# A change to a kernel

A Trainium2 kernel in raw Bass. Each change is traced through the code before it is run; then its result is given, and at the end why.

## The inputs

From the reference program:

~~~python
kernel_name = 'mk_conv_preact_d2_conv_nchw64_r2_44e20b'
~~~

The reference program's inputs, by name, type and shape:

~~~text
x: float32 [2, 32, 48, 48]
L0_conv_W1: float32 [16, 32]
L0_conv_b1: float32 [16]
L0_conv_a1: float32 [1]
L0_conv_W2: float32 [16, 32]
L0_conv_b2: float32 [16]
L0_conv_a2: float32 [1]
L0_conv_Wa: float32 [32, 32]
L0_conv_ba: float32 [32]
L0_conv_aa: float32 [1]
L0_conv_Wd: float32 [32, 32, 3, 3]
L0_conv_bd: float32 [32]
~~~

## The kernel

This version passes the check below. Parts that the changes do not touch are left out, as marked.

~~~python
from contextlib import ExitStack
import concourse.bass as bass
import concourse.mybir as mybir
import numpy as np
F32 = mybir.dt.float32
F32R = mybir.dt.float32r
ALU = mybir.AluOpType
ACT = mybir.ActivationFunctionType
AX = mybir.AxisListType
B, C, H, W = 2, 32, 48, 48
CR = C // 2
Q = H * W
HL, WL = H // 2, W // 2
L = HL * WL
HALF = L // 2
ROWS = 8
CHUNK = ROWS * W
NCH = Q // CHUNK
# ... lines 19 to 23 left out
TPC = 3
JW = W // TPC
NT = B * NCH * TPC
NG = B * NCH
# ... lines 28 to 30 left out
KP = WL + 1
PT = (HL + 2) * KP + 2
KROWS = 5
KB = 5
KEYS = [KROWS * KP] * 4 + [(HL - 4 * KROWS) * KP]
ZT = [1, 2, 3, 4, 5, 0]
TURNED = ["z1", "z2", "z3", "z4", "z5", "z0"]
P0, P1, P2, P3, P4, P5, PAIR0 = 0, 3, 6, 9, 12, 15, (18, 21)
DOWN0, UP5 = 24, 27
COLS = 30
NTILES = 34
SLOT = [P0, P1, P2, P3, P4, P5]
SUMS = {"pair0": 0, "z1": 3, "pair2": 6, "z2": 7, "z3": 12, "pair4": 15, "z4": 16, "z5": 21, "z0": 24}
SUMS_EVERY = {"pair0": 1, "z1": 1, "pair2": 2, "z2": 2, "z3": 1, "pair4": 2, "z4": 2, "z5": 1, "z0": 1}
NSUMS = 27
FLUSH = KB * (NG - LAG) + 1
# ... lines 47 to 50 left out
PLANE = ROWS * GP
# ... lines 52 to 54 left out
BLOCKS = NCH + 2
TILE = ROWS * JW
SLOTS = TPC + 2
BLOCK = SLOTS * TILE
NEAR = 3
SHIFTS = [(0, 3), (-1, 3), (1, 2)]
IM2COL = len(SHIFTS) + 3
EMPTIES = {"mean": "dve", "bias_2": "dve", "bias_1": "dve", "bias_a": "dve", "conv2": "dve", "conv1": "dve", "emb": "dve", "ek": "act", "norm": "dve", "inorm": "dve", "zn": "act", "d1": "dve",
           "d2": "dve"}
BEFORE = [
    ("xs", 0, (0,)), ("mean", 0, (0,)), ("weights", 0, (0,)), ("bias_2", 0, (0,)), ("conv2", 0, (0, 1)),
    ("squares", 0, (0,)), ("bias_1", 0, (0,)), ("conv1", 0, (0, 1)), ("match", 0, (0,)), ("xs", 1, (0,)),
    ("conv1", 0, (2,)), ("match", 0, (1,)), ("conv1", 0, (3,)), ("match", 0, (2,)), ("conv1", 0, (4,)), ("match", 0, (3,)),
    ("conv1", 0, (5,)), ("match", 0, (4,)), ("norm", 0, (0,)), ("conv1", 0, (6,)), ("match", 0, (5,)),
# ... lines 69 to 85 stand in the diff
def stages(b, *names):
    return [(name, b, i) for name, n in names for i in range(n)]
def side_jobs():
    before = [(name, b, k) for name, b, parts in BEFORE for k in parts]
    starts = [(first + int(k * pace), name, b, k) for name, b, n, first, pace in SPREAD for k in range(n)]
    starts.sort(key=lambda job: job[0])
    gaps = {}
    for eng in ("pe", "act", "dve", "pool"):
        gaps[eng] = {}
        for at, name, b, k in starts:
            at += BEHIND_PE.get(eng, {}).get(name, 0)
            gaps[eng].setdefault(divmod(at, 3), []).append((name, b, k))
    behind = stages(1, ("stats", 6), ("deviation", 1), ("x1n", 3), ("zn", 3), ("d1", 2), ("d2", 2))
    return before, gaps, behind
def sums_done(b, name, jb):
    return NSUMS * b + SUMS[name] + SUMS_EVERY[name] * jb + 1
def program(nc, x, params, dct, x1_copy, out):
    before, gaps, behind = side_jobs()
    steps = TPC * NG + BEGIN
# ... lines 105 to 108 left out
    convs = [job for job in plan if job[0] in ("conv2", "conv1", "emb")]
    nfour = sum(name in EMPTIES for name, _, _ in before)
    nfour += sum(name in EMPTIES for (s, _), jobs in gaps["pe"].items() if s < FILL for name, _, _ in jobs)
    def emptied(n):
        eng = EMPTIES[plan[n][0]]
        return eng, sum(EMPTIES[name] == eng for name, _, _ in plan[:n + 1])
    with ExitStack() as ctx:
# ... lines 116 to 119 left out
        def sem(name):
            return ctx.enter_context(nc.semaphore(name))
        def sems(name, n=B):
            return [sem(f"{name}{i}") for i in range(n)]
# ... lines 124 to 129 left out
        lows = sb("lows", [128, 1])
# ... lines 131 to 152 left out
        nt = sb("nt", [128, NTILES, PT])
# ... lines 154 to 169 left out
        with ExitStack() as over:
# ... lines 171 to 175 left out
            mst = tmp("mst", [96, 2, HALF])
            mhi = tmp("mhi", [96, 2, HALF], F32R)
# ... lines 178 to 181 left out
            emb = tmp("emb", [128, HL * KP])
# ... lines 183 to 185 left out
        zn = sb("zn", [W, C, H])
# ... lines 187 to 194 left out
        s_par = sem("params_in")
        s_wdin = sem("output_weights_in")
        s_cos = sem("cos_in")
        s_cosl = sem("cos_split")
        s_d1h = sem("cosine_w_high")
        s_x4 = sems("x_in")
        s_xin = sems("residual_x_in")
        s_vh = sems("match_high_in", NCH)
        s_vl = sems("match_low_in", NCH)
        s_vr = sems("match_ninth_in", NCH)
        s_mhi = sems("match_rows_high")
        s_msp = sems("match_rows_split")
        s_b1 = sem("match_bias_in")
        s_wim = sems("ref_im2col_in")
        s_out = sem("stored")
        s_const = sem("constants")
        s_tiles = sem("tile_edges_zeroed")
        s_edge = sem("row_before_zeroed")
        s_blank = sem("shifted_tiles_zeroed")
        s_bd6 = sem("output_bias")
        dve_chain = sem("dve_chain")
        pool_chain = sem("pool_chain")
        s_comb = sem("quarters_to_channels")
# ... lines 218 to 222 left out
        s_smask = sem("signed_masks")
        s_sv = sems("squares_of_three_rows")
        s_sqp = sems("squares_pool")
        s_slant = sem("slanted")
        s_sign = sem("slope_signs")
        s_zero = sem("operands_zeroed")
        s_bd = sem("output_bias_in")
        s_apart = sems("odd_taps_zeroed")
        s_wd = sem("output_weights_signed")
        s_down0 = sems("row_after_shifted_in", TPC)
        s_up5 = sems("row_before_shifted_in", TPC)
# ... lines 234 to 237 left out
        s_mf = sem("misc_full")
        s_free = {"act": sem("misc_emptied_act"), "dve": sem("misc_emptied_dve")}
        s_mblk = sems("match_blocks")
        s_dup = sems("match_blocks_doubled")
        s_wimg = sems("ref_image")
# ... lines 243 to 245 left out
        s_sq = sems("squares")
# ... lines 247 to 250 left out
        s_sc = sem("scores")
        s_mx = sem("max")
        s_ex = sem("exp")
        s_rec = sem("inverse_sum")
        s_pn = sem("softmax")
# ... lines 256 to 261 stand in the diff
        s_fin = sem("taps_added")
        s_x1 = sems("x1_rows")
        s_var2 = sems("variance2")
        s_root2 = sems("inverse_root2")
        s_x1out = sems("x1_stored")
        s_xr = sems("residual_in")
        s_nb = sem("negative_constants")
# ... lines 269 to 276 left out
        def wait_emptied(eng, name, b, i):
            who, count = emptied(misc_no[name, b, i])
            eng.wait_ge(s_free[who], count)
        def group(eng, name, b, i):
            n = misc_no[name, b, i]
            eng.wait_ge(s_mf, n + 1)
            return bank(n)
        def strided(ap, start, *dims):
            return bass.AP(ap.tensor, ap.offset + start, [list(ap.ap[0])] + [list(d) for d in dims])
        def ninth(eng, n, low, t):
            at = match_rows_at(1 + SHIFTS[2][0], t + 2, 0)
            return eng.dma_start(F(vr[CR * n:CR * (n + 1), CHUNK * t:CHUNK * (t + 1)]),
                                 F(mimg[64 + low:64 + low + CR, at:at + CHUNK]))
        def patches_in(eng, images):
            for g in range(NCH):
                for landed in (s_vh[g], s_vl[g], s_vr[g]):
                    eng.wait_ge(landed, 48 * images)
        def place_free(eng):
            eng.wait_ge(s_mf, misc_no["ek", B - 1, 1] + 1)
            patches_in(eng, B)
            eng.wait_ge(s_wim[B - 1], 16 * IM2COL)
# ... lines 298 to 307 left out
        def tile_of(g, jb):
            t = g % NCH
            return SLOT[t] + jb
        def keys_at(tile, row, n, shift=0):
            at = (row + 1) * KP + 1 + shift
            return nt[:, tile, at:at + n]
        def queries(src, t, jb):
            at = CHUNK * t + TILE * jb
            return src[:, at:at + TILE]
        def match_rows_at(slot, blk, row):
            return BLOCK * blk + TILE * slot + JW * row
        def sums_bank(m):
            return (ps if m >= FLUSH and m // 2 % 2 else zt)[:, m % 2, :]
        def turned(bank, rows, column):
            wrap, plane = divmod(column, TPC)
            return strided(bank[0:rows, :], PLANE * plane + 1 + wrap, (GP, ROWS), (1, JW))
        def planes(bank, rows):
            return strided(bank[0:rows, :], 1, (PLANE, TPC), (GP, ROWS), (1, JW))
# ... lines 326 to 331 stand in the diff
                eng.wait_ge(s_ya, 2 * k + blk // 2 + 1)
            else:
                eng.wait_ge(s_yd, 3 * k + blk // 2 + 1)
        @block.sync
        def _(sp):
            def load_x(b, quarters):
                src = x[b].rearrange("c h w -> c (h w)")
                for r in quarters:
                    sp.dma_start(x4[b][C * r:C * (r + 1), :],
                                 src[:, QUARTER * r:QUARTER * (r + 1)]).then_inc(s_x4[b], 16)
            def im2col(image, at, row, size, full, last, cols, done):
                pitch = image.shape[1]
                for k, (dx, n) in enumerate(SHIFTS):
                    src = image[32 * k:32 * k + CR, at + dx:at + dx + size]
                    src = bass.AP(src.tensor, src.offset, [[pitch, CR], [row, n], [1, size]])
                    dst = full[3 * CR * k:3 * CR * k + n * CR, cols]
                    sp.dma_start(dst, src).then_inc(done, 16)
                at = at + 2 * row + SHIFTS[2][0]
                src = image[64:64 + CR, at:at + size]
                for n in range(3):
# ... lines 352 to 358 stand in the diff
            def match_patches(b, t):
                part = 1 if t + 2 < NEAR else 2
                sp.wait_ge(s_before[b], part)
                sp.wait_ge(s_after[b], part)
                if b:
                    sp.wait_ge(s_sc, TPC * (NCH * (b - 1) + t + 1))
                pitch = mimg.shape[1]
                for low, dst, done in ((0, vh, s_vh[t]), (CR, vl, s_vl[t])):
                    for k, (dx, n) in enumerate(SHIFTS):
                        src = F(mimg[32 * k + low:32 * k + low + CR, :])
                        src = bass.AP(src.tensor, src.offset + match_rows_at(1 + dx, t, 0), [[pitch, CR], [BLOCK, n], [1, CHUNK]])
                        sp.dma_start(F(dst[3 * CR * k:3 * CR * k + n * CR, CHUNK * t:CHUNK * (t + 1)]), src).then_inc(done, 16)
                if b:
                    for n, low in enumerate((0, 0, CR)):
                        ninth(sp, n, low, t).then_inc(s_vr[t], 16)
            def embedding(b):
                wait_emptied(sp, "emb", b, 1)
                if b:
                    sp.wait_ge(s_mf, misc_no["ek", b - 1, 1] + 1)
                for n in range(4):
                    size = HL // 4 * KP
                    for q in range(4):
                        sp.dma_start(emb[C * n:C * (n + 1), size * q:size * (q + 1)],
                                     emq[C * q:C * (q + 1), size * n:size * (n + 1)]).then_inc(s_emb[b], 16)
            def output_weights():
                sp.wait_ge(s_wdin, 1)
                for u in range(2):
                    for v in range(2):
                        for si in range(u + 1):
                            for sj in range(v + 1):
                                tap = 3 * (0 if si else u + 1) + (0 if sj else v + 1)
                                k, n = C * (2 * u + v), C * (2 * si + sj)
                                sp.dma_start(wdf[k:k + C, n:n + C],
                                             params[0:C, P_WD + C * tap:P_WD + C * (tap + 1)]).then_inc(s_wdin, 16)
            def row_after(b):
                for jb in range(TPC):
                    sp.wait_ge(s_pn, TPC * NCH * b + jb + 1)
                    if b:
                        sp.wait_ge(s_add, sums_done(b - 1, "z5", jb))
                    sp.dma_start(nt[0:128 - JW, DOWN0 + jb, :], nt[JW:128, P0 + jb, :]).then_inc(s_down0[jb], 16)
            def row_before(b):
                for jb in range(TPC):
                    sp.wait_ge(s_pn, TPC * (NCH * (b + 1) - 1) + jb + 1)
                    if b:
                        sp.wait_ge(s_add, sums_done(b - 1, "z0", jb))
                    sp.dma_start(nt[JW:128, UP5 + jb, :], nt[0:128 - JW, P5 + jb, :]).then_inc(s_up5[jb], 16)
            load_x(0, range(2))
            load_x(1, range(4))
            sp.dma_start(b1[:, :], bass.AP(params.tensor, params.offset + P_B1, [[0, 6], [NP, CR], [1, 2]])).then_inc(s_b1, 16)
            output_weights()
            for b in range(B):
                sp.dma_start(bd[x1_rows(b), :], params[64:64 + C, P_BD:P_BD + 2]).then_inc(s_bd, 16)
            for b in range(B):
# ... lines 412 to 425 stand in the diff
            row_before(0)
            row_after(1)
            match_patches(1, 3)
            embedding(1)
            match_patches(1, 4)
            match_patches(1, 5)
            for b in range(B):
                if b:
                    row_before(b)
                sp.wait_ge(s_x1[b], 2)
                sp.dma_start(x1_copy[b], x1(b)).then_inc(s_x1out[b], 16)
                sp.wait_ge(s_x1out[b], 16)
                place_free(sp)
                pairs = x1_copy[b].rearrange("(p t) (h w) -> t h p w", t=2, w=W)
                for t in range(2):
                    dst = xr[b][H * t:H * (t + 1), :].rearrange("h (p w) -> h p w", w=W)
                    sp.dma_start(dst, pairs[t]).then_inc(s_xr[b], 16)
            for b in range(B):
                for i in range(2):
                    wait_emptied(sp, "d2", b, i)
                    dst = out[b].rearrange("(g p t) k l -> g t k p l", g=2, t=2)
                    for t in range(2):
                        sp.dma_start(dst[i, t], res[b][H * t:H * (t + 1), CHUNK * i:CHUNK * (i + 1)]
                                     .rearrange("k (p l) -> k p l", l=W)).then_inc(s_out, 16)
            sp.wait_ge(s_out, 16 * 4 * B)
        @block.gpsimd
        def _(pool):
            chain = [0]
            def link(ins):
                chain[0] += 1
                ins.then_inc(pool_chain, 1)
                pool.wait_ge(pool_chain, chain[0])
            link(pool.memset(ident[:, :], 0.0))
# ... lines 459 to 461 left out
            link(pool.memset(mhalf[:, :], -0.5))
            for blk, row in ((0, 0), (BLOCKS - 1, ROWS - 1)):
                at = match_rows_at(1, blk, row)
                link(pool.memset(F(strided(mimg[:, :], at, (TILE, TPC), (1, JW))), 0.0))
            link(pool.memset(F(strided(mimg[32:64, :], match_rows_at(0, 0, 0), (BLOCK, BLOCKS), (JW, ROWS))), 0.0))
            at = match_rows_at(TPC + 1, 0, 0) + JW - 1
            pool.memset(F(strided(mimg[64:96, :], at, (BLOCK, BLOCKS), (JW, ROWS))), 0.0).then_inc(s_const, 2)
# ... lines 469 to 471 left out
            def shifted_tiles():
                pool.memset(nt[:, DOWN0:COLS, KP:PT - KP - 2], 0.0).then_inc(s_blank, 1)
# ... lines 474 to 476 left out
            def pooled(b, _):
                pool.wait_ge(s_x4[b], 16 * 4)
                v = x4[b][:, :].rearrange("p (i u j v) -> p i u j v", u=2, j=WL, v=2)
                if b:
                    pool.wait_ge(s_mf, misc_no["conv2", b - 1, 1] + 1)
                link(pool.tensor_tensor(pairs2.rearrange("p (i u j) -> p i u j", u=2, j=WL), v[:, :, :, :, 0],
                                        v[:, :, :, :, 1], ALU.add))
                v = pairs2.rearrange("p (i u j) -> p i u j", u=2, j=WL)
                pool.tensor_tensor(x2[:, :].rearrange("p (i j) -> p i j", j=WL), v[:, :, 0, :], v[:, :, 1, :],
                                   ALU.add).then_inc(s_x2[b], 1)
                pool.wait_ge(s_x2[b], 1)
            def inverse_root(m, half, var_ready, ready):
                pool.wait_ge(var_ready, 1)
                pool.tensor_tensor(m[:, 3:4], m[:, 1:2], half, ALU.pow).then_inc(ready, 1)
                pool.wait_ge(ready, 1)
            def mean(b, _):
# ... lines 493 to 499 stand in the diff
                src = wimg[32:64, 0:n]
                pool.tensor_tensor(sq[32:64, 1:1 + n], src, src, ALU.mult).then_inc(s_sqp[b], 1)
                pool.wait_ge(s_sqp[b], 1)
                pool.wait_ge(s_sq[b], 2)
                link(pool.tensor_tensor(sv, sq[0:96, 1:1 + L], sq[0:96, 1 + WL:1 + WL + L], ALU.add))
                pool.tensor_tensor(sv, sv, sq[0:96, 1 + 2 * WL:1 + 2 * WL + L], ALU.add).then_inc(s_sv[b], 1)
# ... lines 506 to 509 left out
                pool.tensor_tensor(wdf[:, :], wdf[:, :], sign[:, 2:3].to_broadcast([128, 128]), ALU.mult).then_inc(s_wd, 1)
            def inverse_norms(b, _):
                wait_emptied(pool, "norm", b, 0)
                pool.tensor_tensor(nrm[:, 6:12], nrm[:, 0:6], mhalf[0:96, 0:1].to_broadcast([96, 6]),
                                   ALU.pow).then_inc(s_inv[b], 1)
                pool.wait_ge(s_inv[b], 1)
# ... lines 516 to 531 stand in the diff
                pool.wait_ge(s_apart[b], 1)
            def total(b, name, jb, dst, to, one, row1, other, row2, rows):
                n = KP * rows - 1
                pool.tensor_tensor(nt[:, dst, (to + 1) * KP + 1:(to + 1) * KP + 1 + n],
                                   nt[:, one, (row1 + 1) * KP + 1:(row1 + 1) * KP + 1 + n],
# ... lines 537 to 547 stand in the diff
                        pool.wait_ge(s_up5[at], 16 * (b + 1))
                        total(b, "z0", at, PAIR0[b] + at, 0, PAIR0[b] + at, 0, UP5 + at, -1, HL)
            def row_sums(g, jb):
                b, t = g // NCH, g % NCH
                if t == 0:
                    return
                pool.wait_ge(s_pn, TPC * g + jb + 1)
                if t == 1:
                    total(b, "pair0", jb, PAIR0[b] + jb, -1, P0 + jb, -1, P1 + jb, 0, HL + 1)
                elif t == 2:
                    pool.wait_ge(s_down0[jb], 16 * (b + 1))
                    total(b, "z1", jb, P0 + jb, 0, PAIR0[b] + jb, -1, P2 + jb, 1, HL)
                elif t == 3:
                    if b and jb == 0:
                        pool.wait_ge(s_zt, KB * (NCH * (b - 1) + 5))
                        pool.memset(nt[:, P1:P5, 0:KP], 0.0).then_inc(s_edge, 1)
                        pool.wait_ge(s_edge, b)
                    total(b, "pair2", jb, P2 + jb, -1, P2 + jb, -1, P3 + jb, 0, HL + 1)
                    total(b, "z2", jb, P1 + jb, -1, P2 + jb, 0, P1 + jb, -1, HL)
                elif t == 4:
                    total(b, "z3", jb, P2 + jb, -1, P2 + jb, -1, P4 + jb, 1, HL)
                elif t == 5:
                    total(b, "pair4", jb, P4 + jb, -1, P4 + jb, -1, P5 + jb, 0, HL + 1)
                    total(b, "z4", jb, P3 + jb, -1, P4 + jb, 0, P3 + jb, -1, HL)
            def deviation(b, i):
                rows = x1_rows(b)
                inverse_root(mv2[rows, :], mhalf[rows, :], s_var2[b], s_root2[b])
            handlers = {"xs": pooled, "mean": mean, "squares": squares, "norm": inverse_norms, "residual": odd_taps, "deviation": deviation}
# ... lines 576 to 580 left out
            for s in range(steps):
                if s < NT:
                    row_sums(s // TPC, s % TPC)
                if s >= TPC * NCH and s // TPC % NCH == 0:
                    wrapped_sums(s // TPC // NCH - 1, s % TPC)
# ... lines 586 to 589 left out
        def _(pe):
# ... lines 591 to 605 left out
            def bias_2(b, _):
# ... lines 607 to 609 left out
            def bias_1(b, _):
# ... lines 611 to 613 left out
            def bias_a(b, _):
# ... lines 615 to 617 left out
            def conv2(b, i):
# ... lines 619 to 626 left out
            def conv1(b, i):
# ... lines 628 to 641 left out
            def embed_turned(b, i):
# ... lines 643 to 645 left out
                for k, blk in enumerate(range(4) if i == 0 else range(4, 5)):
                    n, at = KEYS[blk], KROWS * KP * blk
                    last = nc.tensor.matmul(o[0:n, 128 * k:128 * (k + 1)], emb[:, at:at + n], wdf[:, :], start=True,
                                            stop=True)
                last.then_inc(s_mf, 1)
            def norm(b, _):
                pe.wait_ge(s_sv[b], 1)
                pe.wait_ge(s_const, 2)
                o = misc("norm", b, 0)
# ... lines 655 to 658 left out
            def inverse_norms(b, i):
                pe.wait_ge(s_inv[b], 1)
                o = misc("inorm", b, i)
# ... lines 662 to 666 left out
            def scores(t):
                g, jb = t // TPC, t % TPC
                b, i = g // NCH, g % NCH
                if i == 0 and jb == 0:
# ... lines 671 to 674 left out
                for n, (m, w, landed) in enumerate(passes):
                    if jb == 0:
                        pe.wait_ge(landed, 48 * (b + 1))
                    for h in range(2):
                        last = nc.tensor.matmul(scores_of(t)[:, h, 0:HALF], queries(m, i, jb), w[b][:, HALF * h:HALF * (h + 1)],
                                                start=n == 0, stop=n == 3)
                last.then_inc(s_sc, 1)
            def turn(k, blk):
                b = k // NCH
# ... lines 684 to 690 stand in the diff
                    wait_copied(pe, m - 2)
                if m < 2 or FLUSH < m < FLUSH + 3:
                    pe.wait_ge(s_ex, FILL if m < 2 else NT)
                place, dr = place_of(k)
                first, second = COLS + 2 * (k % 2), COLS + 2 * (k % 2) + 1
                work = ((first, 0, 0), (first, 1, -1), (second, 2, 0), (place + 2, 1, 1), (place + 2, 3, -1), (place, -1, 1))
                for at, (tile, column, shift) in enumerate(work):
                    last = nc.tensor.matmul(turned(sums_bank(m), n, column), keys_at(tile, r + dr, n, shift),
                                            ident[:, :], start=at == 0, stop=at == len(work) - 1, is_transpose=True,
                                            skip_group_check=True)
                last.then_inc(s_zt, 1)
            def values(k, blk):
                b, n = k // NCH, KEYS[blk]
                wait_copied(pe, KB * k + blk)
                if blk == 0:
                    if k % NCH == 0:
                        wait_emptied(pe, "ek", b, 1)
# ... lines 708 to 711 left out
                nc.tensor.matmul(yt[:, k % 2, 0:CHUNK], kf[b][0:n, blk, :], yf[0:n, blk, :], start=blk == 0,
                                 stop=blk == KB - 1).then_inc(s_mb, 1)
            def x1_turned(b, i):
                part = x1_rows(b)
                pe.wait_ge(s_xd[b], i + 1)
                o = misc("zn", b, i)
                for k in range(16):
                    at = W * (16 * i + k)
                    last = nc.tensor.transpose(o[0:W, C * k:C * (k + 1)], xd[part, at:at + W], ident[part, part])
                last.then_inc(s_mf, 1)
            def cosine_w(b, i):
                pe.wait_ge(s_cos, 16)
                wait_emptied(pe, "zn", b, 2)
                o = misc("d1", b, i)
                for k in range(8):
                    c = 16 * i + 2 * k
                    last = nc.tensor.matmul(o[0:2 * H, W * k:W * (k + 1)], zn[:, c:c + 2, :].rearrange("w c h -> w (c h)"),
                                            cosm[0:W, 0:W], start=True, stop=True)
                last.then_inc(s_mf, 1)
            def cosine_h(b, i):
                pe.wait_ge(s_cosl, 1)
                wait_emptied(pe, "d1", b, i)
# ... lines 734 to 744 left out
            for s in range(steps):
# ... lines 746 to 770 left out
                if 0 <= k < NG - LAG and j == 1:
                    values(k, 0)
                    turn(k, 2)
                if 0 <= k < NG - LAG and j == 2:
# ... lines 775 to 777 left out
                if 0 <= k < NG - LAG and j == 1:
                    values(k, 1)
                    turn(k, 3)
                if 0 <= k < NG - LAG and j == 2:
# ... lines 782 to 784 left out
            values(NG - 1, 3)
            values(NG - 1, 4)
            perform(behind, handlers)
        @block.scalar
        def _(act):
            def zeros():
                act.wait_ge(s_const, 2)
                def zero(dst, done):
                    shape = list(dst.shape)
                    one = strided(ones[0:shape[0], :], 0, *[(0, n) for n in shape[1:]])
                    nc.scalar.activation(dst, one, ACT.Copy, scale=0.0).then_inc(done, 1)
                zero(nt[:, 0:COLS, 0:KP], s_tiles)
                zero(nt[:, 0:COLS, PT - KP - 2:], s_tiles)
                zero(strided(nt[:, 0, :], KP, (PT, DOWN0), (KP, HL)), s_tiles)
                for b in range(B):
# ... lines 800 to 810 stand in the diff
                    after(b, 1)
                    after(b, 2)
            def after(b, part):
                act.wait_ge(s_dup[b], part)
                first, n = ((0, NEAR), (NEAR, BLOCKS - NEAR))[part - 1]
                dims = (BLOCK, n), (JW, ROWS), (1, JW - 1)
                nc.scalar.activation(strided(mimg[64:96, :], match_rows_at(TPC + 1, first, 0), *dims),
                                     F(strided(mimg[64:96, :], match_rows_at(1, first, 0) + 1, *dims)),
                                     ACT.Copy).then_inc(s_after[b], 1)
# ... lines 820 to 824 left out
            def residual(b, _):
# ... lines 826 to 829 left out
            def slant(name, b, i, rows, which):
                o = group(act, name, b, i)
                k = convs.index((name, b, i))
                wait_emptied(act, ("bias_1", "bias_2", "bias_a")[which], b, 0)
                if k >= 2:
                    wait_emptied(act, *convs[k - 2])
                nc.scalar.activation(slanted[0:rows, k % 2, :], o[0:rows, 0:HALF], ACT.Identity,
                                     bias=sbias[0:rows, b, which:which + 1],
                                     scale=par[0:rows, P_A1 + which:P_A1 + which + 1]).then_inc(s_slant, 1)
            def embed_turned(b, i):
                o = group(act, "ek", b, i)
                n, first, blocks = (KEYS[0], 0, 4) if i == 0 else (KEYS[4], 4, 1)
                nc.scalar.activation(kf[b][0:n, first:first + blocks, :],
                                     o[0:n, 0:128 * blocks].rearrange("p (k c) -> p k c", c=128),
# ... lines 844 to 850 stand in the diff
                nc.scalar.activation(sq[0:32, 1:1 + n], wimg[0:32, 1:1 + n], ACT.Square).then_inc(s_sq[b], 1)
                nc.scalar.activation(sq[64:96, 1:1 + n], wimg[64:96, 2:2 + n], ACT.Square).then_inc(s_sq[b], 1)
            def keys_high(b, i):
                if b == 0:
                    act.wait_ge(s_zero, 3)
                cols = slice(HALF * i, HALF * (i + 1))
                act.wait_ge(s_wsc[b], i + 1)
                nc.scalar.activation(wh[b][:, cols], wim[:, cols], ACT.Copy).then_inc(s_whi[b], 1)
                wait_emptied(act, "inorm", b, i)
                nc.scalar.activation(wr[b][0:48, cols], wim8[0:48, cols], ACT.Copy).then_inc(s_whi[b], 1)
            def exp(t):
                g, jb = t // TPC, t % TPC
# ... lines 863 to 865 left out
                if g >= NCH:
                    act.wait_ge(s_zt, KB * (g - NCH + 1))
                nc.scalar.activation(strided(nt[:, tile_of(g, jb), :], KP + 1, (KP * HL // 2, 2), (KP, HL // 2), (1, WL)),
                                     strided(scores_of(t)[:, 0, :], 0, (512, 2), (WL, HL // 2), (1, WL)), ACT.Exp,
                                     bias=negm[:, t % 2:t % 2 + 1], accum_out=psm[:, t % 2:t % 2 + 1]).then_inc(s_ex, 1)
            def softmax(t):
                k = t % 2
                act.wait_ge(s_rec, t + 1)
                tile = nt[:, tile_of(t // TPC, t % TPC), KP + 1:KP + KP * HL]
                nc.scalar.activation(tile, tile, ACT.Copy, scale=rps[:, k:k + 1]).then_inc(s_pn, 1)
            def sums_copied(k, blk):
                n, m = KEYS[blk], KB * k + blk
                act.wait_ge(s_zt, m + 1)
                if k:
                    act.wait_ge(s_mb, m - KB + 1)
                else:
                    act.wait_ge(s_mf, misc_no["norm", B - 1, 0] + 1)
                nc.scalar.activation(strided(yf[0:n, blk, :], 0, (1, TPC), (W, ROWS), (TPC, JW)), planes(sums_bank(m), n),
                                     ACT.Copy).then_inc(s_ya, 1)
            def x1_turned(b, i):
                if i == 0:
                    if b:
                        act.wait_ge(s_mf, misc_no["d1", b - 1, 1] + 1)
# ... lines 889 to 893 left out
            def cosine_w(b, i):
                if b and i == 0:
                    act.wait_ge(s_mf, misc_no["d2", b - 1, 1] + 1)
                o = group(act, "d1", b, i)
                nc.scalar.activation(d1h[:, CHUNK * i:CHUNK * (i + 1)], o[0:2 * H, 0:CHUNK], ACT.Copy).then_inc(s_d1h, 1)
            handlers = {"match": match_high, "ninth": ninth_taps, "ninths": lambda b, i: ninth_taps(b, 3 + i), "residual": residual, "conv2": lambda b, i: slant("conv2", b, i, 96, 1),
                        "conv1": lambda b, i: slant("conv1", b, i, 96, 0),
                        "emb": lambda b, i: slant("emb", b, i, 128, 2),
                        "ek": embed_turned, "squares": squares, "keys": keys_high,
                        "zn": x1_turned, "d1": cosine_w}
# ... lines 904 to 930 left out
        def _(dve):
            chain = [0]
            def link(ins):
                chain[0] += 1
                ins.then_inc(dve_chain, 1)
                dve.wait_ge(dve_chain, chain[0])
# ... lines 937 to 939 left out
            def statistics(b, _):
# ... lines 941 to 946 left out
                nc.vector.scalar_tensor_tensor(out=mv[:, 1:2], in0=mv[:, 0:1], scalar=mv[:, 0:1], in1=mv[:, 1:2],
                                               op0=ALU.mult, op1=ALU.add).then_inc(s_stat[b], 1)
            def mean(b, _):
# ... lines 950 to 953 left out
                nc.vector.tensor_scalar(gm[b][:, 1:2], gm[b][:, 2:3], -1.0, GN_EPS, ALU.mult, ALU.add).then_inc(s_var[b], 1)
# ... lines 955 to 964 left out
            def slope_signs():
# ... lines 966 to 969 left out
                link(nc.vector.scalar_tensor_tensor(out=kscale[:, :], in0=sign[:, 0:1], scalar=SOFTMAX_SCALE,
                                                    in1=sign[:, 1:2], op0=ALU.mult, op1=ALU.mult))
                link(nc.vector.tensor_scalar(smask[:, 0, :], mask[:, :], sign[:, 1:2], 0.25, ALU.mult, ALU.mult))
                link(nc.vector.tensor_scalar_mul(smask[:, 1, :], mask[:, :], sign[:, 2:3]))
                nc.vector.tensor_scalar_mul(smask1[:, :].rearrange("p (q n) -> p q n", n=6), strided(mask[:, :], 0, (1, 4), (0, 6)), sign[:, 0:1]).then_inc(s_smask, 1)
            def weights(b, _):
# ... lines 976 to 987 left out
            def embed_weights(b, _):
                if b:
                    dve.wait_ge(s_mf, misc_no["emb", b - 1, 1] + 1)
# ... lines 991 to 996 left out
            def biases(name, b, rows, col):
                o = group(dve, name, b, 0)
                given = par[0:rows, P_B1 + col:P_B1 + col + 1]
                if name == "bias_1":
                    dve.wait_ge(s_b1, 16)
                    given = b1[:, 0:1]
                link(nc.vector.scalar_tensor_tensor(out=bias[0:rows, b, col:col + 1], in0=given,
                                                    scalar=sign[0:rows, col:col + 1], in1=o[0:rows, 0:1], op0=ALU.mult,
                                                    op1=ALU.subtract))
# ... lines 1006 to 1012 stand in the diff
                o = group(dve, name, b, i)
                dve.wait_ge(s_slant, k + 1)
                w = list(dst.shape)[-1]
                nc.vector.scalar_tensor_tensor(out=dst, in0=o[0:rows, 0:HALF].rearrange("p (h w) -> p h w", w=w),
                                               scalar=bias[0:rows, b, which:which + 1],
                                               in1=slanted[0:rows, k % 2, :].rearrange("p (h w) -> p h w", w=w),
                                               op0=ALU.add, op1=ALU.max).then_inc(s_free["dve"], 1)
            def ref_image(b, i):
# ... lines 1021 to 1024 left out
                at = WL + 1 + HALF * i
                prelu("conv2", b, i, 96, 1, wimg[:, at:at + HALF].rearrange("p (h w) -> p h w", w=WL))
                if i == 1:
                    wait_emptied(dve, "conv2", b, 1)
                    edges(wimg[:, WL:], WL, HL, s_wimg[b])
            def match_rows(b, i):
                if i >= 2:
                    dve.wait_ge(s_msp[b], i - 1)
                elif b:
                    dve.wait_ge(s_msp[b - 1], ROWS - 1 + i)
                rows = mst[:, i % 2, :].rearrange("p (h w) -> p h w", w=W)
                prelu("conv1", b, i, 96, 0, rows)
            def match_image(b, i):
                if i == 0:
# ... lines 1039 to 1044 stand in the diff
                nc.vector.tensor_tensor(strided(mimg[:, :], match_rows_at(1, 1, i), (TILE, TPC), (BLOCK, HALF // W), (1, JW)),
                                        rows, high, ALU.subtract).then_inc(s_msp[b], 1)
                if i == ROWS - 1:
                    dve.wait_ge(s_msp[b], ROWS)
                    rows = (TILE, TPC), (1, TILE - JW)
                    nc.vector.tensor_copy(strided(mimg[:, :], match_rows_at(1, 0, 1), *rows),
                                          F(strided(mimg[:, :], match_rows_at(1, NCH, 0), *rows))).then_inc(s_dup[b], 1)
# ... lines 1052 to 1057 left out
            def columns_before(b, first, n):
                dims = (BLOCK, n), (JW, ROWS), (1, JW - 1)
                nc.vector.tensor_copy(strided(mimg[32:64, :], match_rows_at(0, first, 0) + 1, *dims),
                                      F(strided(mimg[32:64, :], match_rows_at(TPC, first, 0), *dims))).then_inc(s_before[b], 1)
            def embed(b, i):
                if b and i == 0:
                    dve.wait_ge(s_emb[b - 1], 16 * 16)
                prelu("emb", b, i, 128, 2, strided(emq[:, :], HL // 2 * KP * i, (KP, HL // 2), (1, WL)))
            def norms(b, _):
                o = group(dve, "norm", b, 0)
                nc.vector.tensor_scalar_max(nrm[:, 0:6], o[0:96, 0:6], NORM_EPS ** 2).then_inc(s_free["dve"], 1)
            def keys_scaled(b, i):
                dve.wait_ge(s_wim[b], 16 * IM2COL)
                o = group(dve, "inorm", b, i)
# ... lines 1072 to 1076 left out
            def keys_low(b, i):
                wait_emptied(dve, "inorm", b, i)
# ... lines 1079 to 1081 left out
                link(nc.vector.tensor_tensor(wl[b][:, cols], wim[:, cols], F(wh[b][:, cols]), ALU.subtract))
                link(nc.vector.tensor_tensor(wr[b][0:32, cols], wim8[0:32, cols], F(wr[b][0:32, cols]), ALU.subtract))
# ... lines 1084 to 1092 left out
            def sums_copied(k, blk):
                n, m = KEYS[blk], KB * k + blk
                dve.wait_ge(s_zt, m + 1)
                if k:
                    dve.wait_ge(s_mb, m - KB + 1)
                else:
# ... lines 1099 to 1104 stand in the diff
                    dve.wait_ge(s_mb, KB * (k + 1))
                    if k % NCH == 0:
                        dve.wait_ge(s_xres[b], 1)
                        dve.wait_ge(s_apart[b], 1)
                rows = ROWS - 1 if si and t == NCH - 1 else ROWS
                both = v2[2 * C * b:2 * C * (b + 1), :]
                image = strided(both, W * (t + si), (W * NCH, rows), (1, W))
                tap = strided(yt[2 * C * si:2 * C * (si + 1), k % 2, :], 0, (W, rows), (1, W))
                nc.vector.scalar_tensor_tensor(out=image, in0=tap, scalar=1.0 / 6.0, in1=image, op0=ALU.mult,
                                               op1=ALU.add).then_inc(s_fin, 1)
                dve.wait_ge(s_fin, 2 * k + si + 1)
            def join_taps(b, part):
                first, n = ((2, 4), (0, 2))[part]
                dims = (W * NCH, ROWS), (W, n), (1, W - 1)
                even = strided(x1(b), W * first + 1, *dims)
                odd = strided(v2[2 * C * b + C:2 * C * (b + 1), :], W * first, *dims)
                nc.vector.tensor_tensor(even, even, odd, ALU.add).then_inc(s_x1[b], 1)
                dve.wait_ge(s_x1[b], part + 1)
            def x1_statistics(b, i):
                rows = strided(x1(b), W * CLASSES[i], (W * NCH, ROWS), (1, W))
                link(nc.vector.bn_stats(bnst2[x1_rows(b), i, :], rows))
            def x1_deviation(b, _):
                variance(x1_rows(b), bnst2, mv2, s_var2[b])
            def x1_normalise(b, i):
                if i == 0:
                    dve.wait_ge(s_root2[b], 1)
                    if b:
                        dve.wait_ge(s_mf, misc_no["zn", b - 1, 2] + 1)
# ... lines 1133 to 1137 left out
            def cosine_w_low(b, i):
                o = group(dve, "d1", b, i)
# ... lines 1140 to 1148 left out
            def result(b, i):
# ... lines 1150 to 1153 left out
                nc.vector.tensor_tensor(res[b][:, cols], o[0:2 * H, 0:CHUNK], xr[b][:, cols],
                                        ALU.add).then_inc(s_free["dve"], 1)
            handlers = {"xs": statistics, "mean": mean, "weights": weights, "wst": embed_weights,
                        "bias_2": lambda b, i: biases("bias_2", b, 96, 1),
                        "bias_1": lambda b, i: biases("bias_1", b, 96, 0),
                        "bias_a": lambda b, i: biases("bias_a", b, 128, 2),
                        "conv2": ref_image, "conv1": match_rows, "match": match_image, "emb": embed, "norm": norms,
                        "inorm": keys_scaled, "keys": keys_low, "stats": x1_statistics, "deviation": x1_deviation,
                        "x1n": x1_normalise, "residual": cosine_split, "d1": cosine_w_low, "d2": result}
            constants()
            perform(before, handlers)
            for b in range(B):
                dve.wait_ge(s_bd, 16 * B)
                nc.vector.tensor_scalar_mul(bd6[x1_rows(b), :], bd[x1_rows(b), 0:1], 1.0 / 6.0).then_inc(s_bd6, 1)
            maximum(0)
            for s in range(steps):
                k, j = divmod(s - BEGIN, TPC)
# ... lines 1171 to 1183 left out
                if k >= 0 and j == 0:
                    sums_copied(k, 0)
                perform(gaps["dve"].get((s, 1), []), handlers)
                if k >= 0 and j == 1:
                    sums_copied(k, 2)
                if k >= 0 and j == 2:
# ... lines 1190 to 1195 stand in the diff
            finish(NG - 1, 1)
            join_taps(B - 1, 1)
            perform(behind[4:], handlers)
def kernel(**inputs):
    import concourse.bacc as bacc
    from concourse.bass_utils import run_bass_kernel_spmd
# ... lines 1202 to 1206 left out
        rows = slice(32 * r, 32 * (r + 1))
# ... lines 1208 to 1216 left out
    for b in range(B):
# ... lines 1218 to 1222 left out
    ins = [nc.dram_tensor(n, v.shape, F32, kind="ExternalInput").ap() for n, v in arrays.items()]
    out = nc.dram_tensor("out", (B, C, H, W), F32, kind="ExternalOutput").ap()
    x1_copy = nc.dram_tensor("x1_copy", (B, C, H * W), F32, kind="Internal").ap()
    program(nc, *ins, x1_copy, out)
    return run_bass_kernel_spmd(nc, [arrays], core_ids=[0]).results[0]["out"]
~~~

## The check

Each version is built for the chip and then run in the instruction-level simulator with its race detector on. The run must end, and the outputs must be finite and agree with the reference within bounds. A version can fail by a data race, a semaphore race, a deadlock, NaN or inf, wrong values, a read of memory that it has not written, or a refusal by the build. The simulator fills memory that was never written with NaN and refuses most reads of bytes that still belong to an earlier tile.

## Change 1, to the kernel above

~~~diff
--- before.py
+++ after.py
@@ -69,17 +69,17 @@
     ("conv1", 0, (7,)), ("match", 0, (6, 7)), ("ninth", 0, (0, 1, 2)), ("inorm", 0, (0, 1)), ("keys", 0, (0, 1)),
     ("mean", 1, (0,))]
 SPREAD = [
-    ("wst", 0, 1, 0, 1), ("bias_a", 0, 1, 1, 1), ("emb", 0, 2, 3, 1), ("ninths", 0, 3, 4, 5),
-    ("weights", 1, 1, 9, 1), ("bias_2", 1, 1, 11, 1), ("conv2", 1, 2, 12, 2), ("bias_1", 1, 1, 15, 1),
-    ("squares", 1, 1, 17, 1), ("conv1", 1, 8, 18, 3), ("ek", 0, 2, 21, 2), ("match", 1, 8, 21, 3),
-    ("norm", 1, 1, 25, 1), ("inorm", 1, 2, 43, 3), ("keys", 1, 2, 46, 3),
-    ("wst", 1, 1, 50, 1), ("bias_a", 1, 1, 53, 1), ("residual", 0, 1, 33, 1),
-    ("emb", 1, 2, 57, 3), ("ek", 1, 2, 80, 2), ("residual", 1, 1, 66, 1),
-    ("stats", 0, 6, 98, 1), ("deviation", 0, 1, 105, 1), ("x1n", 0, 3, 109, 2), ("zn", 0, 3, 115, 1),
-    ("d1", 0, 2, 122, 2), ("d2", 0, 2, 128, 2)]
+    ("wst", 0, 1, 0, 1), ("bias_a", 0, 1, 1, 1), ("weights", 1, 1, 1, 1), ("emb", 0, 2, 2, 1), ("ninths", 0, 3, 4, 4),
+    ("bias_2", 1, 1, 4, 1), ("conv2", 1, 2, 5, 1), ("bias_1", 1, 1, 7, 1), ("squares", 1, 1, 8, 1),
+    ("conv1", 1, 8, 9, 3.5), ("match", 1, 8, 11, 3.5),
+    ("norm", 1, 1, 14, 1), ("ek", 0, 2, 28, 2), ("inorm", 1, 2, 25, 3.5), ("keys", 1, 2, 40, 3),
+    ("wst", 1, 1, 46, 1), ("bias_a", 1, 1, 47, 1), ("residual", 0, 1, 33, 1),
+    ("emb", 1, 2, 51, 3), ("ek", 1, 2, 80, 2), ("residual", 1, 1, 66, 1),
+    ("stats", 0, 6, 98, 1), ("deviation", 0, 1, 105, 1), ("x1n", 0, 3, 113, 2), ("zn", 0, 3, 119, 1),
+    ("d1", 0, 2, 126, 2), ("d2", 0, 2, 132, 2)]
 CLASSES = [2, 3, 4, 5, 0, 1]
 BEHIND_PE = {
-    "act": {"conv2": 1, "conv1": 1, "emb": 1, "ek": 1, "zn": 1, "d1": 1},
+    "act": {"conv2": 1, "conv1": 1, "emb": 1, "ek": 1, "zn": 1, "d1": 1, "match": 2},
     "dve": {"mean": 2, "bias_2": 2, "bias_1": 2, "bias_a": 2, "conv2": 2, "conv1": 2, "emb": 2, "norm": 2,
             "inorm": 2, "keys": 1, "match": 1, "d1": 2, "d2": 2},
     "pool": {"mean": 3, "norm": 3, "squares": 1, "deviation": 1}}
@@ -256,6 +256,8 @@
         s_add = sem("row_sums")
         s_zt = sem("sums_turned")
         s_pair = sem("columns_paired")
+        s_last = sem("last_row_sums")
+        s_other = sem("last_columns_paired")
         s_ya = sem("sums_copied_act")
         s_yd = sem("sums_copied_dve")
         s_mb = sem("taps_block_done")
@@ -326,6 +328,15 @@
         def place_of(k):
             b, i = k // NCH, k % NCH
             return ((P0, 0), (P1, -1), (P2, -1), (P3, -1), (P4, -1), (PAIR0[b], 0))[i]
+        def add_pair(eng, k, which):
+            place, dr = place_of(k)
+            at = (dr + 1) * KP + 1
+            dst = nt[:, COLS + 2 * (k % 2) + which, :]
+            if which == 0:
+                return eng.tensor_tensor(dst[:, at - 1:at + KP * HL], nt[:, place, at - 1:at + KP * HL],
+                                         nt[:, place + 1, at:at + KP * HL + 1], ALU.add)
+            return eng.tensor_tensor(dst[:, at:at + KP * HL], nt[:, place + 2, at:at + KP * HL],
+                                     nt[:, place + 1, at - 1:at + KP * HL - 1], ALU.add)
         def wait_copied(eng, m):
             k, blk = m // KB, m % KB
             if blk % 2:
@@ -352,7 +363,7 @@
                     sp.dma_start(last[CR * n:CR * (n + 1), cols], src).then_inc(done, 16)
             def ref_patches(b):
                 sp.wait_ge(s_const, 6)
-                sp.wait_ge(s_wimg[b], 1)
+                sp.wait_ge(s_wimg[b], 2)
                 if b:
                     sp.wait_ge(s_w[b - 1], 2)
                 im2col(wimg, 1, WL, L, wim, wim8, slice(0, L), s_wim[b])
@@ -412,14 +423,12 @@
                 sp.dma_start(x1(b), x[b].rearrange("c h w -> c (h w)")).then_inc(s_xin[b], 16)
             sp.dma_start(cosm[:, :], dct).then_inc(s_cos, 16)
             ref_patches(0)
-            for t in range(4):
+            for t in range(NCH):
                 match_patches(0, t)
             sp.wait_ge(s_tiles, NTILE_EDGES)
             sp.wait_ge(s_blank, 1)
             row_after(0)
-            match_patches(0, 4)
             embedding(0)
-            match_patches(0, 5)
             ref_patches(1)
             for t in range(3):
                 match_patches(1, t)
@@ -493,7 +502,7 @@
                 inverse_root(gm[b][:, :], mhalf[:, :], s_var[b], s_root[b])
             def squares(b, _):
                 pool.wait_ge(s_const, 6)
-                pool.wait_ge(s_wimg[b], 1)
+                pool.wait_ge(s_wimg[b], 2)
                 if b:
                     pool.wait_ge(s_mf, misc_no["norm", b - 1, 0] + 1)
                 n = L + 2 * WL
@@ -516,16 +525,7 @@
             def pair(k, which):
                 if k >= 2:
                     pool.wait_ge(s_zt, KB * (k - 1))
-                place, dr = place_of(k)
-                at = (dr + 1) * KP + 1
-                dst = nt[:, COLS + 2 * (k % 2) + which, :]
-                if which == 0:
-                    ins = pool.tensor_tensor(dst[:, at - 1:at + KP * HL], nt[:, place, at - 1:at + KP * HL],
-                                             nt[:, place + 1, at:at + KP * HL + 1], ALU.add)
-                else:
-                    ins = pool.tensor_tensor(dst[:, at:at + KP * HL], nt[:, place + 2, at:at + KP * HL],
-                                             nt[:, place + 1, at - 1:at + KP * HL - 1], ALU.add)
-                ins.then_inc(s_pair, 1)
+                add_pair(nc.gpsimd, k, which).then_inc(s_pair, 1)
                 pool.wait_ge(s_pair, 2 * k + which + 1)
             def odd_taps(b, _):
                 pool.memset(v2[2 * C * b + C:2 * C * (b + 1), :], 0.0).then_inc(s_apart[b], 1)
@@ -537,11 +537,13 @@
                                    nt[:, other, (row2 + 1) * KP + 1:(row2 + 1) * KP + 1 + n],
                                    ALU.add).then_inc(s_add, 1)
                 pool.wait_ge(s_add, sums_done(b, name, jb))
-                if name in TURNED and jb:
+                if name in TURNED and jb and (b < B - 1 or name != "z5"):
                     pair(NCH * b + TURNED.index(name), jb - 1)
             def wrapped_sums(b, jb):
                 for n in (2 * jb, 2 * jb + 1):
                     name, at = ("z5", "z0")[n // TPC], n % TPC
+                    if b == B - 1 and name == "z0":
+                        continue
                     if name == "z5":
                         total(b, "z5", at, P4 + at, -1, P4 + at, -1, DOWN0 + at, 1, HL)
                     else:
@@ -684,7 +686,10 @@
                 n, r = KEYS[blk], KROWS * blk
                 m = KB * k + blk
                 if blk == 0:
-                    pe.wait_ge(s_pair, 2 * (k + 1))
+                    if k < NG - 2:
+                        pe.wait_ge(s_pair, 2 * (k + 1))
+                    else:
+                        pe.wait_ge(s_other, 2 * (k - NG + 3))
                 if m >= FLUSH + 3:
                     wait_copied(pe, m - 4)
                 elif m >= 2:
@@ -800,11 +805,14 @@
                     zero(wr[b][:, :], s_zero)
                 zero(vr[:, :], s_zero)
             def match_high(b, i):
+                if b:
+                    if i == ROWS - 1:
+                        after(b, 1)
+                        after(b, 2)
+                    return
                 wait_emptied(act, "conv1", b, i)
                 if i >= 2:
                     act.wait_ge(s_msp[b], i - 1)
-                elif b:
-                    act.wait_ge(s_msp[b - 1], ROWS - 1 + i)
                 nc.scalar.activation(mhi[:, i % 2, :], mst[:, i % 2, :], ACT.Copy, scale=lows[0:96, 0:1]).then_inc(s_mhi[b], 1)
                 if i == ROWS - 1:
                     act.wait_ge(s_msp[b], ROWS)
@@ -844,7 +852,7 @@
                                      ACT.Copy).then_inc(s_free["act"], 1)
             def squares(b, _):
                 act.wait_ge(s_const, 6)
-                act.wait_ge(s_wimg[b], 1)
+                act.wait_ge(s_wimg[b], 2)
                 if b:
                     act.wait_ge(s_sv[b - 1], 1)
                 n = L + 2 * WL
@@ -1006,7 +1014,7 @@
                 nc.vector.tensor_tensor(sbias[0:rows, b, col:col + 1], bias[0:rows, b, col:col + 1],
                                         par[0:rows, P_A1 + col:P_A1 + col + 1], ALU.mult).then_inc(s_free["dve"], 1)
             def edges(image, row, rows, ready):
-                link(nc.vector.memset(strided(image[32:64, :], row, (row, rows)), 0.0))
+                nc.vector.memset(strided(image[32:64, :], row, (row, rows)), 0.0).then_inc(ready, 1)
                 nc.vector.memset(strided(image[64:96, :], 1, (row, rows)), 0.0).then_inc(ready, 1)
             def prelu(name, b, i, rows, which, dst):
                 k = convs.index((name, b, i))
@@ -1039,6 +1047,11 @@
                     dve.wait_ge(s_const, 4)
                     if b:
                         patches_in(dve, b)
+                if b:
+                    wait_emptied(dve, "conv1", b, i)
+                    if i:
+                        dve.wait_ge(s_msp[b], i)
+                    nc.vector.tensor_scalar_mul(mhi[:, i % 2, :], mst[:, i % 2, :], lows[0:96, 0:1]).then_inc(s_mhi[b], 1)
                 dve.wait_ge(s_mhi[b], i + 1)
                 high = F(mhi[:, i % 2, :]).rearrange("p (j t w) -> p j t w", j=TPC, w=JW)
                 rows = mst[:, i % 2, :].rearrange("p (j t w) -> p j t w", j=TPC, w=JW)
@@ -1099,6 +1112,23 @@
                     dve.wait_ge(s_mf, misc_no["norm", B - 1, 0] + 1)
                 nc.vector.tensor_copy(strided(yf[0:n, blk, :], 0, (1, TPC), (W, ROWS), (TPC, JW)),
                                       planes(sums_bank(m), n)).then_inc(s_yd, 1)
+            def last_sums():
+                b, g = B - 1, NG - 1
+                for at in range(TPC):
+                    if at == 0:
+                        dve.wait_ge(s_add, sums_done(b, "z4", TPC - 1))
+                    dve.wait_ge(s_up5[at], 16 * B)
+                    n = KP * HL - 1
+                    dst = nt[:, PAIR0[b] + at, KP + 1:KP + 1 + n]
+                    nc.vector.tensor_tensor(dst, dst, nt[:, UP5 + at, 1:1 + n], ALU.add).then_inc(s_last, 1)
+            def last_pair(k):
+                dve.wait_ge(s_zt, KB * (k - 1))
+                if k == NG - 2:
+                    dve.wait_ge(s_add, sums_done(B - 1, "z5", TPC - 1))
+                else:
+                    dve.wait_ge(s_last, TPC)
+                for which in range(2):
+                    add_pair(nc.vector, k, which).then_inc(s_other, 1)
             def finish(k, si):
                 b, t = k // NCH, ZT[k % NCH]
                 if si == 0:
@@ -1190,6 +1220,10 @@
                     sums_copied(k, 4)
                     if k and (k - 1) % NCH >= NCH - 2:
                         join_taps((k - 1) // NCH, (k - 1) % NCH - (NCH - 2))
+                if k == NG - 4 and j == 2:
+                    last_sums()
+                if k >= NG - 3 and j == 2 and k < NG - 1:
+                    last_pair(k + 1)
                 perform(gaps["dve"].get((s, 2), []), handlers)
             perform(behind[:4], handlers)
             finish(NG - 1, 0)
~~~

### Trace

1. The hunks in order.
- SPREAD: side jobs move; `inorm` 1 now starts at 25, `keys` 1 at 40, `ek` 0 at 28, `match` 1 at 11 with pace 3.5.
- BEHIND_PE: `match` on ACT is delayed by 2 gaps.
- New semaphores `s_last`, `s_other`.
- `add_pair` is factored out; it writes `nt` tiles 30 to 33.
- `s_wimg` waits go from 1 to 2 on SP, Pool and ACT; `edges` increments `ready` twice.
- SP issues `match_patches(0, 0..5)` before `row_after(0)`.
- `total` skips `pair` for b=1, `z5`; `wrapped_sums` skips b=1, `z0`.
- PE `turn` waits on `s_other` for k = 10, 11.
- ACT `match_high` for b=1 no longer writes `mhi` and returns early; DVE `match_image` writes `mhi`.
- DVE gains `last_sums` and `last_pair`.

2. Constants: W=48, ROWS=8, CHUNK=384, NCH=6, NG=12, NT=36, KB=5, KP=25, HL=24, PT=652, HALF=288.

3. `edges`. The two memsets touch partitions 32:64 and 64:96, which are disjoint. Each increments `s_wimg[b]`, and all three printed waiters now ask for 2. Only the total of 2 is waited on, so this closes. `ref_image` is the only printed caller.

4. ACT `match_high` for b=1, i=7. The old path ran `act.wait_ge(s_msp[b], ROWS)` before `after`; the early return drops it. Does `after` still see finished data? It waits `s_dup[b] >= part`. DVE increments `s_dup` only after `dve.wait_ge(s_msp[b], ROWS)`. `after(1,1)` reads blocks 0..2, slot 1, of partitions 64:96; block 0's rows 1..7 come from the first `s_dup` copy and blocks 1, 2 from the `s_msp` writes. Both are covered. The second `s_dup` increment lies in lines left out.

5. Overwriting `mimg` slot TPC+1 by `after(1, …)`: image 0's patch DMAs read it. DVE runs `patches_in(dve, b)` at i=0, and that precedes `s_dup[1]` in the chain. Ordered.

6. Position of ACT's `after` calls. `match` 1 starts are 11+int(3.5k): 11, 14, 18, 21, 25, 28, 32, 35. ACT runs i=7 at 37 and DVE at 36. DVE at i=0 (gap 12) needs all six patch sets of image 0. SP now issues them before `row_after(0)`, needing only `s_before[0]`, `s_after[0]` from the BEFORE list. `s_vr` for image 0 needs `ninths` on ACT at 4, 8, 12. ACT's job at 12 depends on nothing from DVE's gap 12 in the printed lines, so no cycle appears there.

7. DVE writes `mhi` for b=1. Operands: out `mhi` is F32R in SBUF, in `mst` F32, pointer scalar `lows[0:96, 0:1]`, all starting at partition 0. The passing DVE code writes `wl` and `mimg` under what `F(...)` suggests are F32R names. The Trainium skill does not say that DVE refuses an F32R output.
- Read of `mst` slot i%2: `wait_emptied(dve, "conv1", b, i)` closes it. `conv1` on DVE falls at 9+int(3.5k)+2 = 11, 14, 18, …, each one gap before `match` at 12, 15, 19, so the wait can be met.
- Overwrite of `mhi` slot: `s_msp[1] >= i` covers the subtract of i-2.
- For i=0 the old wait `s_msp[0] >= 7` is gone. `match_rows(1, 0)` waits `s_msp[b - 1] >= ROWS - 1 + i` = 7 earlier on the same DVE, and 8 for i=1. Closed.
- `match_rows(1,i)` overwriting `mst`: `s_msp[1] >= i-1` covers the subtract, which itself waited on `s_mhi`. Closed.
- `lows`: its writer is left out. Even if another engine writes it, ACT read it for image 0 and DVE waited on `s_mhi[0]`, so the order carries through.

8. `s_pair` counts. Pool now pairs k=0..9, giving 20. For b=1 `z5` (k=10) and `z0` (k=11) are skipped. PE waits 2(k+1) for k<10, at most 20. For k=10 it waits `s_other >= 2*(10-12+3)` = 2, for k=11 4. DVE increments twice per `last_pair`, called with 10 (k=9) and 11 (k=10). The second call waits `s_zt >= 50`, which means turn 9 is complete. Turn 9 block 3 is issued at k=9, j=1; block 4's place is left out.

9. Can increment 3 of `s_other` land before PE's wait for 2? It cannot: `sums_copied(10, 0)`, earlier on DVE than `last_pair(11)`, waits `s_zt >= 51`, which PE's turn 10 raises only behind that wait. All increments come from one FIFO engine, on completion, so a value of 2 still names the first two. No ambiguity.

10. `s_add`. With `z0` of b=1 skipped, who waits for `sums_done(1, "z0")`? `row_before(b)` waits for b-1 = 0 only. `z5` for b=1 is 27+21+jb+1 = 49..51, reached by Pool. Closed.

11. `last_sums`, at k=8, j=2. It waits `sums_done(1,"z4",2)` = 27+16+4+1 = 48, produced in `row_sums` at s=35. The indices match the removed `total`: dst (0+1)·25+1 = 26, other (-1+1)·25+1 = 1, n=599. Does it overwrite `PAIR0[1]` under a reader? `pair0` (28..30) and `z1` (31..33) precede 48. `s_up5[at] >= 32` closes the DMA. Could it deadlock? `row_before(1)` on SP follows `match_patches(1,5)` and needs `s_pn` 34..36, which needs DVE's `s_rec` for tile 35. BEGIN is left out. Pool did `z5`/`z0` at s=36..38, and DVE's `last_sums` sits at s = BEGIN+26. With the `ek` 0 wait at gap 28 (s≈9) for `values(0,0)`, BEGIN is near 9 or more, so s≈35 or later. The position of `s_rec` within that step is not printed.

12. `last_pair(10)`: dst tiles 30, 31, last read by turn 8, closed by `s_zt >= 45`. Pool's write of k=8 there precedes turn 8. It reads P4 tiles 12..14, closed by `s_add >= 51`. Pool's `z5` needs `s_down0` only; the dropped `pair` wait `s_zt >= 45` also guarded `z5` at=2's write of tile 14, but at=0, 1 never had it, and turns 8, 9 read P2, P3. `total(pair4)` writes P4 in place as before.

13. `last_pair(11)`: reads tiles 21..23 after `s_last >= 3`. PE turn 11 reads `place` and `place+2` directly, ordered through `s_other >= 4` behind `s_last`. The two adds write different tiles; both inputs start at partition 0. Columns 25..625 lie below 652.

14. Rescheduled jobs. `weights` 1 moves to gap 1, ahead of `bias_a` 0 and `emb` 0 on some engines; its waits are left out. `inorm` 1 on PE at 25 waits `s_inv[1]` from Pool at 17. DVE `keys_scaled` at 27 waits `s_wim[1]`; SP issues `ref_patches(1)` after `row_after(0)` (`s_pn` 3) and `embedding(0)` (emb at gaps 2 to 5), both early. It writes `wim` in place, and `keys` at 40 reads after `wait_emptied`/`s_wsc`. `inorm` holds its bank only until DVE empties it. `mean` 1 sits in BEFORE, ahead of `weights` 1. `squares` 1 on ACT at 8 follows `conv2` slants at 6, 7; DVE finishes `ref_image` at 8. `bias_1` 1 on DVE at 9 precedes ACT's `conv1` slant at 10. `nfour` changes with jobs before FILL, and is computed from the schedule.

15. Weighing. No printed line gives a certain fault. Possible ones, in order: a deadlock in `last_sums` if DVE's `s_rec` for tile 35 comes later in its stream, and a race from the early `weights` 1 in unprinted code. The riskiest new access is `last_pair(11)` reading `PAIR0[1]`, closed by `dve.wait_ge(s_last, TPC)`. The forecast is a pass.

Verdict before the run: it passes the check (chance of passing: 66 in 100).

### Result

The version passed the check.

## Why change 1 passed

A near version failed with a data race:

~~~text
RaceCondition: Single-core race (core 0)
READ(mst) without proper synchronization with prior op WRITE(mst) which is DVE instruction #101, but this READ is only synchronized with DVE instructions through #100.
Prior Instruction I-2656 : DVE TensorScalarPtr wait:S[slanted]>=16 out=[dt.float32@mst_set+288:[[576, 96], [1, 288]]] in=[dt.float32@pm_set+512:[[1024, 96], [1, 288]], dt.float32@bias_set+3:[[6, 96], [1, 1]], dt.float32@slanted_set+288:[[576, 96], [1, 288]]] op0=AluOpType.add reverse0=False op1=AluOpType.max reverse1=False apply_transpose=False is_tensor_scalar_addr=False is_scalar_tensor_tensor=True is_tensor_tensor_scan=False negate_second_output=False  update:S[misc_emptied_dve]++1
[cut]
~~~

From that version to this one:

~~~diff
--- before.py
+++ after.py
@@ -1049,4 +1049,5 @@
                         patches_in(dve, b)
                 if b:
+                    wait_emptied(dve, "conv1", b, i)
                     if i:
                         dve.wait_ge(s_msp[b], i)
~~~

The riskiest place is the job moved from ACT to DVE for b=1: `nc.vector.tensor_scalar_mul(mhi[:, i % 2, :], mst[:, i % 2, :], lows[0:96, 0:1])`. It reads the `mst` slot that `match_rows` wrote through `prelu` on the same engine. That write increments only `s_free["dve"]`, so `wait_emptied(dve, "conv1", b, i)` is what orders the read. Before the change ACT held the same wait, and the subtract in `match_image` inherited the order through `s_mhi`.

The near version lacks that line. The message's prior instruction, I-2656, has out `mst_set+288` (slot 1, HALF = 288), waits `slanted>=16` and updates `misc_emptied_dve`. In `convs`, BEFORE gives indices 0 to 9, `emb` 0 and `conv2` 1 give 10 to 13, so k = 15 is `conv1` 1, i=1, on DVE gap 14. The read is cut from the message; it is likely the multiply at gap 15. Its only wait, `s_msp[1] >= 1`, names the i=0 subtract from gap 12, older than the write.

The rule comes from the message and from the Trainium skill, "VectorE: DVE Perf Modes": a read-after-write between two DVE instructions with no explicit drain between them needs a semaphore wait, and stale reads were measured on trn2. That page also reports that one intervening DVE op removed them, while the message flags this pair because the read's synchronization stops at DVE instruction #100 and the write is #101. Neither version was run on a chip.

The trace in hindsight. The forecast was right. Step 7 decided it by naming `wait_emptied(dve, "conv1", b, i)` for the `mst` read, though step 15 ranked `last_pair(11)` as riskiest instead.

Step 13 is off by one in "Columns 25..625": for k=11, `at` is 26, and the second input of the first add, `at:at + KP * HL + 1`, reaches column 626. That still lies below 652.

Steps 4, 6, 8, 11 and 14 rested on left-out lines; step 11 guessed BEGIN. The run settles, for the simulator, the `last_sums` deadlock, the early `weights` 1 and the F32R output on DVE.

To carry over. When a read moves onto the engine that wrote the buffer, check that the wait on the writer's completion semaphore moves with it; DVE program order does not order the read after the write.
